# A change to a kernel

A Trainium2 kernel in raw Bass. Each change is traced through the code before it is run; then its result is given, and at the end why.

## The inputs

From the reference program:

~~~python
kernel_name = 'mk_xattn_seq_d1_seqx_r4_9cd3ae'
~~~

The reference program's inputs, by name, type and shape:

~~~text
x: float32 [8, 256, 512]
ctx_2048: float32 [8, 256, 512]
mask_BxS2_bf1: bool [8, 256]
L0_xattn_ln1_w: float32 [512]
L0_xattn_ln1_b: float32 [512]
L0_xattn_q_w: float32 [512, 512]
L0_xattn_q_b: float32 [512]
L0_xattn_k_w: float32 [512, 512]
L0_xattn_k_b: float32 [512]
L0_xattn_v_w: float32 [512, 512]
L0_xattn_v_b: float32 [512]
L0_xattn_cproj_w: float32 [512, 512]
L0_xattn_cproj_b: float32 [512]
L0_xattn_ln2_w: float32 [512]
L0_xattn_ln2_b: float32 [512]
L0_xattn_fc_w: float32 [512, 2048]
L0_xattn_fc_b: float32 [2048]
L0_xattn_proj_w: float32 [2048, 512]
L0_xattn_proj_b: float32 [512]
~~~

## The kernel

This version passes the check below. Parts that the changes do not touch are left out, as marked.

~~~python
import numpy as np
import concourse.bass as bass
from concourse import mybir
from contextlib import ExitStack
fp32 = mybir.dt.float32
fp32r = mybir.dt.float32r
bf16 = mybir.dt.bfloat16
fp16 = mybir.dt.float16
u8 = mybir.dt.uint8
ALU = mybir.AluOpType
ACT = mybir.ActivationFunctionType
AX = mybir.AxisListType
def xattn_kernel(nc, x, ctx_in, mask, ln1_w, ln1_b, q_w, q_b, k_w, k_b, v_w, v_b, c_w, c_b,
                 ln2_w, ln2_b, fc_w, fc_b, proj_w, proj_b, out):
    B, LQ, D = x.shape
    LK = ctx_in.shape[1]
    H, HD = 16, 32
    INNER = fc_w.shape[1]
    P = 128
    KT = D // P
    TT = LQ // P
    KC = LK // P
    GH = P // HD
    NG = H // GH
    GROUPS = B * NG
    FT = INNER // P
    CH = 4
    CW = CH * P
    CHUNKS = B * LQ // CW
    VW = 1 + 3 * HD
    VW_LO = 1 + 2 * HD
    SCALE = float(HD) ** -0.5
    EPS = 1e-5
    PSHIFT = 7.5
    MASKED = float(2.0 ** 127)
    MAXROWS = 3 * HD + 1
    SUBROWS = 3 * HD + 3
    SCALE32 = float(np.float32(SCALE))
    ctx = ExitStack()
    with ctx:
        def sb(name, shape, dt, offset):
            return nc.alloc_sbuf_tensor_at(name, shape, dt, offset=offset)
        BASE = 16512
        KB = 1024
        hidden = sb("hidden", [P, B * TT, D], fp32, BASE)
        C0 = BASE + 32 * KB
        ident = sb("ident", [P, P], fp32, C0)
        cols = sb("cols", [P, 6 * KT + FT], fp32, C0 + 512)
        maskcol = sb("maskcol", [P, B * KC], fp32, C0 + 704)
        maskcol_raw = sb("maskcol_raw", [P, B * KC], u8, C0 + 768)
        stats = sb("stats", [P, 2, 6], fp32, C0 + 800)
        mv = sb("mv", [P, 2, 2], fp32, C0 + 864)
        rstd = sb("rstd", [P, 2], fp32, C0 + 896)
        mhalf = sb("mhalf", [P, 2], fp32, C0 + 928)
        vareps = sb("vareps", [P, 2], fp32, C0 + 960)
        maskbias = sb("maskbias", [P, KC], fp32, C0 + 992)
        scratch = sb("scratch", [P, 1], fp32, C0 + 1024)
        act_scratch = sb("act_scratch", [P, 1], fp32, C0 + 672)
        R0 = C0 + 1056
        w_att = sb("w_att", [P, 4, 2, KT, D], fp32r, R0)
        w_att_raw = sb("w_att_raw", [P, 4, 2, KT, D], fp32, R0)
        A1 = R0 + 64 * KB
        stacks = sb("stacks", [P, H, 2, LQ], fp32r, A1)
        qst, kst = stacks[:, :, 0], stacks[:, :, 1]
        A2 = A1 + 32 * KB
        att_t = sb("att_t", [P, 2, KT, LQ], fp32r, A2)
        p32 = sb("p32", [P, 2, 2 * LQ], fp32, A2 + 8 * KB)
        p_hi = sb("p_hi", [P, 6, 2 * LQ], fp16, A2 + 12 * KB)
        p_lo = sb("p_lo", [P, 6, 2 * LQ], fp16, A2 + 18 * KB)
        VB = H * VW * 2
        A3 = R0 + 131 * KB
        xs = sb("xs", [P, 2, KT, LQ], fp32r, A3)
        cs = sb("cs", [P, 2, KT, LK], fp32r, A3 + 8 * KB)
        ctx_sb = sb("ctx_sb", [P, KC, D], fp32, A3 + 16 * KB)
        xn = sb("xn", [P, 2, TT, D // 2], fp32, A3 + 20 * KB)
        x_t = sb("x_t", [P, KT, LQ], fp32, A3 + 20 * KB)
        qk = sb("qk", [P, 4, LQ], fp32r, A3 + 24 * KB)
        v32 = sb("v32", [P, KC, D], fp32, A3 + 28 * KB)
        A4 = A3 + 32 * KB
        att = sb("att", [P, TT, D], fp32, A4)
        vb_bc = sb("vb_bc", [P, D], fp32, A4 + 4 * KB)
        cb_bc = sb("cb_bc", [P, D], fp32, A4 + 6 * KB)
        A5 = A4 + 8 * KB
        negm = sb("negm", [P, TT, GH], fp32, A5)
        m12 = sb("m12", [P, TT, 3 * GH], fp32r, A5 + 32)
        rl = sb("rl", [P, TT, H], fp32, A5 + 160)
# ... lines 87 to 92 stand in the diff
        w_mlp_raw = [sb(f"w_mlp_raw{i}", [P, 4, D], fp32, R0 + 8 * KB * i) for i in range(FT)]
        y_hi = sb("y_hi", [P, KT, CW], fp32r, A3)
        y_lo = sb("y_lo", [P, KT, CW], fp32r, A3 + 8 * KB)
        yn = sb("yn", [P, 2, D], fp32, A3 + 16 * KB)
        y_t = sb("y_t", [P, KT, CW], fp32, A3 + 20 * KB)
        h32 = sb("h32", [P, 2, CW], fp32, A3 + 28 * KB)
# ... lines 99 to 117 stand in the diff
            v1_cast v_cast v_rest v_split v_added max_taken m_hi_done m_lo_done pv_taken att_normed hidden_added
            ln_stats ln_mv ln_var ln_rstd x_normed cb_added x_hi_done x_lo_done ctx_hi_done ctx_lo_done
            qk_stored stack_filled0 stack_filled1 m_stored
            w2_hi w2_lo fc_mm proj_mm y_tr y_affine y_normed y_hi_done y_lo_done h_done h_hi_done h_lo_done
            pb_loaded pb_added out_added y_stats y_mv y_var y_rstd""".split()
        s = {n: ctx.enter_context(nc.semaphore(n)) for n in names}
        wqk_loaded = [ctx.enter_context(nc.semaphore(f"wqk_loaded{c}")) for c in range(NG)]
        wv_loaded = [ctx.enter_context(nc.semaphore(f"wv_loaded{h}")) for h in range(2)]
        w2_loaded = [ctx.enter_context(nc.semaphore(f"w2_loaded{i}")) for i in range(FT)]
        stack_filled = [s["stack_filled0"], s["stack_filled1"]]
        SMALL = 2 * 16
        FILLS = (4 + 1) * 16
        def wait(eng, sem, value):
            if not isinstance(value, int) or value > 0:
                eng.wait_ge(s[sem] if isinstance(sem, str) else sem, value)
        def batch(b):
            return not isinstance(b, int) or 0 <= b < B
        def group(G):
            return not isinstance(G, int) or 0 <= G < GROUPS
        USES = [("qk", 3, 3), ("ctx", 0, 1), ("m", 1, 1), ("ctx", 1, 1), ("c", 1, -2),
                ("qk", 0, 4), ("att", 0, -1), ("m", 2, 2), ("att", 1, -1), ("qk", 1, 5),
                ("v", 0, 1), ("m", 3, 3), ("v", 1, 1), ("qk", 2, 6), ("m", 0, 4),
                ("c", 0, -1), ("x", 0, 2), ("x", 1, 2)]
        def p_slot(g, u):
            return (g % 2) * 2 + u if u < 2 else 2 + u
        def emptied(it, kind, n, off):
            if kind in ("qk", "m"):
                G = it * NG + off
                if not group(G):
                    return None
                return ("qk_lo_done", (G + 1) * 2) if kind == "qk" else ("mrow_ready", G + 1)
            b = it + off
            if not batch(b) or (kind == "ctx" and isinstance(b, int) and b == 0):
                return None
            return {"v": ("v_added", b * 2 + (n + 1)), "att": ("att_lo_done", b * 2 + (n + 1)),
                    "c": ("hidden_added", b * 2 + (n + 1)), "x": (("x_affine_act", "x_affine_dve")[n], b * 2 + 2),
                    "ctx": ("ctx_lo_done", b * 2 + (n + 1))}[kind]
        def use_of(kind, n):
            return [u[:2] for u in USES].index((kind, n))
        def bank_of(it, kind, n):
            k = use_of(kind, n)
            for back in range(k - 2, k - 2 - 2 * len(USES), -2):
                before = emptied(it + back // len(USES), *USES[back % len(USES)])
                if before:
                    wait(nc.tensor, *before)
                    break
            return psum[:, MS + k % 2, :]
        def ctx_bank(b, j):
            return psum[:, PV + j, :] if isinstance(b, int) and b == 0 else in_bank("ctx", j)
        def in_bank(kind, n):
            return psum[:, MS + use_of(kind, n) % 2, :]
        def iterations(eng, step, first=None):
            if first:
                first()
            for it in range(-2, 2):
                step(it, it % 2)
            with eng.Fori(1, B // 2 - 1) as pair:
                for q in range(2):
                    step(pair * 2 + q, q)
            for it in range(B - 2, B + 2):
                step(it, it % 2)
        def chunks(eng, body):
            body(0, True)
            with eng.Fori(1, CHUNKS - 1) as c:
                body(c, False)
            body(CHUNKS - 1, False)
        def has_next(c):
            return not isinstance(c, int) or c < CHUNKS - 1
        def hidden_tile(j):
            if isinstance(j, int):
                return hidden[:, j, :]
            return hidden[:, bass.ds(j, 1), :].rearrange("p o d -> p (o d)")
        def fills_upto(G, parity):
# ... lines 191 to 195 left out
        def _(sp):
            def address_follows():
                sp.wait_ge(s["pool_consts"], 1)
# ... lines 199 to 216 left out
            def load_small(dst, src, sem):
                with nc.allow_non_contiguous_dma(reason="per-partition vectors, a few KB"):
# ... lines 219 to 238 left out
            sp.wait_ge(s["mask_ready"], 1)
            sp.wait_ge(s["pool_consts"], 5)
# ... lines 241 to 249 left out
            def store_maxima(it, off):
                G = it * NG + off
                if group(G):
                    slot = slice(GH * (off % NG), GH * (off % NG) + GH)
                    address_follows()
                    wait(sp, "mrow_ready", G + 1)
                    sp.dma_start(qst[3 * HD:3 * HD + 3, slot, :].bitcast(fp32),
                                 mrow[:, :].bitcast(fp32)).then_inc(s["m_stored"], 16)
            def fill_stacks(it, off):
# ... lines 259 to 262 left out
                slot = slice(GH * (off % NG), GH * (off % NG) + GH)
                b = it + off // NG
                if isinstance(G, int) and G == 0:
                    sp.wait_ge(s["mask_stored"], 16)
                address_follows()
                wait(sp, "st_mm", (G - 3) * 4)
                row = mask_rows[b:b + 1] if isinstance(b, int) else mask_rows[bass.ds(b, 1)]
                sp.dma_start(stacks[3 * HD:3 * HD + 1, slot, :, :].bitcast(fp32),
                             row.rearrange("b (o n) q -> b o n q", o=1).to_broadcast([1, GH, 2, LK])).then_inc(filled, 16)
                address_follows()
                wait(sp, "qk_stored", (G + 1) * 16)
                by_dim = qk_rows[off % 2].rearrange("(h d) f -> d h f", h=GH)
                for r, first in ((1, QHI), (2, QLO)):
                    sp.dma_start(stacks[HD * r:HD * r + HD, slot, :, :].rearrange("d h n q -> d h (n q)").bitcast(fp32),
                                 by_dim[:, :, first * LQ:(first + 2) * LQ]).then_inc(filled, 16)
                for n, part in enumerate((QHI, KHI)):
                    sp.dma_start(stacks[0:HD, slot, n, :].bitcast(fp32),
                                 by_dim[:, :, part * LQ:(part + 1) * LQ]).then_inc(filled, 16)
                if isinstance(G, int) and G == 0:
                    wait(sp, "x_loaded", 16)
                    sp.dma_start(hidden[:, TT:2 * TT, :], x_rows(x, 1)).then_inc(s["x_loaded"], 16)
                    load_qk_piece(3)
                    load_small(maskcol_raw[:, :], mask.rearrange("b (c p) -> p (b c)", p=P), "maskcol_loaded")
                if isinstance(G, int) and G == 1:
                    wait(sp, "ctx_tr", 2)
                    sp.dma_start(ctx_sb[:, :, :], x_rows(ctx_in, 1)).then_inc(s["ctx_loaded"], 16)
                    sp.dma_start(w_att_raw[:, 3, 1, :, :], c_w.rearrange("(k p) n -> p k n", p=P)).then_inc(s["wc_loaded"], 16)
                if isinstance(G, int) and G == GROUPS - 1:
                    wait(sp, "qk_proj", GROUPS)
                    wait(sp, "v_proj", B * 2)
                    for i in range(6):
                        load_tile(i)
            def step(it, q):
                store_qk(it, 3)
                load_x(it, 2)
                store_maxima(it, 1)
                fill_stacks(it, 3)
                load_ctx(it, 2)
                store_qk(it, 4)
                store_maxima(it, 2)
                fill_stacks(it, 4)
                store_qk(it, 5)
                fill_stacks(it, 5)
                store_maxima(it, 3)
                store_qk(it, 6)
                store_maxima(it, 4)
                fill_stacks(it, 6)
            def load_tile(i):
                sp.dma_start(w_mlp_raw[i][:, 1, :].rearrange("p (k f) -> p k f", k=KT),
                             fc_w[:, i * P:(i + 1) * P].rearrange("(k p) f -> p k f", p=P)).then_inc(w2_loaded[i], 16)
                sp.dma_start(w_mlp_raw[i][:, 3, :], proj_w[i * P:(i + 1) * P, :]).then_inc(w2_loaded[i], 16)
            iterations(sp, step)
            wait(sp, "c_proj", B * 2)
            sp.dma_start(pb_bc[:, :], proj_b.rearrange("(o n) -> o n", o=1).to_broadcast([P, D])).then_inc(s["pb_loaded"], 16)
            for i in range(6, FT):
                load_tile(i)
            def store(c, first):
                for t in range(CH):
                    wait(sp, "out_added", c * CH + (t + 1))
                    address_follows()
                    rows = out_rows(c * CH + t)
                    src = hidden[:, c * CH + t, :] if isinstance(c, int) else hidden[:, bass.ds(c * CH + t, 1), :].rearrange("p o d -> p (o d)")
                    sp.dma_start(rows, src).then_inc(s["out_stored"], 16)
            def out_rows(j):
                flat = out.rearrange("b (t p) d -> (b t) p d", p=P)
                return flat[j] if isinstance(j, int) else flat[bass.ds(j, 1)].rearrange("o p d -> (o p) d")
            chunks(sp, store)
            sp.wait_ge(s["out_stored"], 16 * B * TT)
        @block.gpsimd
        def _(pool):
            def small(dst, src, sem):
                with nc.allow_non_contiguous_dma(reason="per-partition vectors, a few KB"):
                    pool.dma_start(dst, src).then_inc(s[sem], 16)
            def column(v):
# ... lines 337 to 342 stand in the diff
                               base=0, pattern=[[-1, P]], channel_multiplier=1).then_inc(s["ident_ready"], 1)
            pool.memset(mhalf[:, :], -0.5).then_inc(s["pool_consts"], 1)
            pool.wait_ge(s["pool_consts"], 1)
            pool.memset(m12[:, :, :].bitcast(fp32), 0.0).then_inc(s["pool_consts"], 1)
            for tile in vparts[0] + vparts[1]:
                ins = pool.memset(tile[:, :, 0:1], 1.0)
            ins.then_inc(s["pool_consts"], 1)
            pool.memset(maskrow[:, 0, :], 1.0).then_inc(s["pool_consts"], 1)
            pool.wait_ge(s["pool_consts"], 4)
            pool.memset(kst[3 * HD:3 * HD + 3, :, :].bitcast(fp32), 1.0).then_inc(s["pool_consts"], 1)
            pool.wait_ge(s["pool_consts"], 5)
            def inverse_std(b, n, var_sem, out_sem):
                wait(pool, var_sem, b + 1)
                pool.tensor_tensor(rstd[:, 0:n], vareps[:, 0:n], mhalf[:, 0:n], ALU.pow).then_inc(s[out_sem], 1)
            def first():
                inverse_std(0, TT, "ln_var", "ln_rstd")
                small(vb_bc[:, :], repeated(v_b), "small_loaded")
                small(cb_bc[:, :], repeated(c_b), "small_loaded")
                for h in range(2):
                    pool.wait_ge(s["w_hi_act"], h + 1)
                    cut = slice(2 * h, 2 * h + 2)
                    pool.tensor_tensor(w_att[:, 2, 1, cut, :], w_att_raw[:, 2, 1, cut, :], w_att[:, 2, 0, cut, :].bitcast(fp32),
                                       ALU.subtract).then_inc(s["w_lo_v"], 1)
                for dst, src in ((cols[:, LN2W:LN2W + KT], ln2_w), (cols[:, LN2B:LN2B + KT], ln2_b),
                                 (cols[:, FCB:FCB + FT], fc_b)):
                    small(dst, column(src), "mlp_columns_loaded")
            def split_c_weight():
                pool.wait_ge(s["w_hi_act"], 3)
                pool.tensor_tensor(w_att[:, 3, 1, :, :], w_att_raw[:, 3, 1, :, :], w_att[:, 3, 0, :, :].bitcast(fp32),
                                   ALU.subtract).then_inc(s["w_lo_pool"], 1)
            def x_inverse_std(it, off):
                b = it + off
                if batch(b) and not (isinstance(b, int) and b == 0):
                    inverse_std(b, TT, "ln_var", "ln_rstd")
            def normalise(it, off, t):
                b = it + off
                if batch(b):
                    wait(pool, "pv_taken", (b + 1) * 16)
                    a = att[:, t, :].rearrange("p (h d) -> p h d", h=H)
                    pool.tensor_tensor(a, a, rl[:, t, :].rearrange("p (h o) -> p h o", o=1).to_broadcast([P, H, HD]),
                                       ALU.mult).then_inc(s["att_normed"], 1)
            def low_p(it, off, u):
                G = it * NG + off
                if group(G):
                    wait(pool, "p_hi_done", (G * 4) + (u + 1))
                    wait(pool, "pv_mm", (G - 1 if u < 2 else G) * 2)
                    slot = p_slot(off, u)
                    pool.tensor_tensor(p_lo[:, slot, :], p32[:, u % 2, :], p_hi[:, slot, :],
                                       ALU.subtract).then_inc(s["p_lo_done"], 1)
            def add_c_bias(it, off, t):
                b = it + off
                if batch(b):
                    if isinstance(b, int) and b == 0:
                        split_c_weight() if t == 0 else None
                        wait(pool, "small_loaded", SMALL)
                    wait(pool, "x_normed", (b + 1) * 2)
                    h = hidden_tile(b * TT + t)
                    pool.tensor_tensor(h, h, cb_bc[:, :], ALU.add).then_inc(s["cb_added"], 1)
            def step(it, q):
                low_p(it, 0, 0)
                normalise(it, -1, 0)
                low_p(it, 0, 1)
                normalise(it, -1, 1)
                low_p(it, 0, 2)
                low_p(it, 0, 3)
                add_c_bias(it, 0, 1)
                after(it, 0)
                low_p(it, 1, 0)
                low_p(it, 1, 1)
                low_p(it, 1, 2)
                low_p(it, 1, 3)
                after(it, 1)
                low_p(it, 2, 0)
# ... lines 416 to 448 left out
        def _(act):
            act.wait_ge(s["ident_ready"], 1)
# ... lines 451 to 479 left out
            def exps(it, off, u):
# ... lines 481 to 485 left out
                if off % NG == 0 and u == 0:
                    wait(act, "maskbias_ready", it + off // NG + 1)
                wait(act, "st_mm", n + 1)
                wait(act, "p_lo_done", n - 1)
                act.activation(p32[:, u % 2, :], psum[:, ST + kc, :], ACT.Exp, bias=maskbias[:, kc:kc + 1], scale=SCALE32)
                wait(act, "pv_mm", (G - 1 if u < 2 else G) * 2)
                act.activation(p_hi[:, p_slot(off, u), :], psum[:, ST + kc, :], ACT.Exp, bias=maskbias[:, kc:kc + 1],
# ... lines 493 to 525 left out
            def maxima_out(it, off):
                G = it * NG + off
                if group(G):
                    wait(act, "m_tr", G + 1)
                    wait(act, "m_stored", G * 16)
                    act.activation(mrow[:, :], in_bank("m", off % NG)[0:3 * GH, 0:LQ], ACT.Copy).then_inc(s["mrow_ready"], 1)
# ... lines 532 to 559 left out
            def mask_columns(it, off):
                b = it + off
                if batch(b):
                    if isinstance(b, int) and b == 0:
                        act.wait_ge(s["mask_ready"], 3)
                    wait(act, "p_hi_done", b * 16)
                    cut = slice(b * KC, (b + 1) * KC) if isinstance(b, int) else bass.ds(b * KC, KC)
                    act.activation(maskbias[:, :], maskcol[:, cut], ACT.Copy).then_inc(s["maskbias_ready"], 1)
# ... lines 568 to 614 left out
            def gelu(F, f):
                wait(act, "fc_mm", F + 1)
                wait(act, "h_lo_done", F - 1)
                act.activation(h32[:, f % 2, :], psum[:, FC + f % 2, :], ACT.Gelu_apprx_tanh,
                               bias=cols[:, FCB + f:FCB + f + 1]).then_inc(s["h_done"], 1)
            def after(it, g):
                if not isinstance(it, int):
                    return
                if (it, g) == (B - 1, 2):
                    act.wait_ge(s["mlp_columns_loaded"], 3 * 16)
                    wait(act, "x_lo_done", B)
                    wait(act, "qk_stored", GROUPS * 16)
# ... lines 627 to 647 left out
        def _(dve):
# ... lines 649 to 654 left out
            def first():
                statistics(0, [t for t in range(TT)], "ln_stats", "ln_mv", "ln_var")
                dve.wait_ge(s["maskrow_loaded"], 16)
                dve.tensor_scalar(maskrow[:, 1, :], mrow_raw[:, :], MASKED, -MASKED, ALU.mult, ALU.add).then_inc(s["mask_ready"], 1)
# ... lines 659 to 669 left out
            def mask_columns():
                dve.wait_ge(s["maskcol_loaded"], 16)
                dve.tensor_scalar(maskcol[:, :], maskcol_raw[:, :], SCALE32 * MASKED, -SCALE32 * MASKED,
                                  ALU.mult, ALU.add).then_inc(s["mask_ready"], 1)
                dve.wait_ge(s["mask_ready"], 2)
                dve.tensor_scalar_add(maskcol[:, :], maskcol[:, :], PSHIFT).then_inc(s["mask_ready"], 1)
            def maximum(it, off, h):
# ... lines 677 to 682 left out
                dve.tensor_reduce(out=negm[:, :, h:h + 1], in_=psum[:, MX + h % 2, :].rearrange("p (t k) -> p t k", t=TT),
                                  axis=AX.X, op=ALU.max, negate=True).then_inc(s["max_taken"], 1)
            def split_maxima(it, off):
# ... lines 686 to 690 left out
                dve.tensor_copy(m12[:, :, GH:2 * GH], negm[:, :, :]).then_inc(s["m_hi_done"], 1)
                wait(dve, "m_hi_done", G + 1)
                dve.tensor_tensor(m12[:, :, 2 * GH:3 * GH], negm[:, :, :], m12[:, :, GH:2 * GH].bitcast(fp32),
# ... lines 694 to 747 left out
            def third_part(it, q, off, kc):
                b = it + off
                if batch(b):
                    wait(dve, "v_cast", b * 2 + (kc + 1))
                    part = vparts[(q + off) % 2][kc]
                    dve.tensor_tensor(part[:, :, 1 + 2 * HD:VW], v32[:, kc, :].rearrange("p (h d) -> p h d", h=H),
# ... lines 754 to 798 left out
            def products_out(it, off, t):
# ... lines 800 to 806 left out
                rows = psum[:, PV + t, 0:GH * VW].rearrange("p (h c) -> p h c", c=VW)
                h0 = GH * g
                dve.tensor_reduce(out=att[:, t, h0 * HD:(h0 + GH) * HD].rearrange("p (h d) -> p h d", h=GH),
                                  in_=rows[:, :, 1:VW].rearrange("p h (s d) -> p h d s", s=3),
                                  axis=AX.X, op=ALU.add).then_inc(s["pv_taken"], 1)
                dve.reciprocal(rl[:, t, h0:h0 + GH], rows[:, :, 0]).then_inc(s["pv_taken"], 1)
# ... lines 813 to 881 left out
                wait(dve, "y_affine", (c + 1) * CH * KT)
                wait(dve, "fc_mm", c * FT)
                for k in range(KT):
                    dve.tensor_copy(y_hi[:, k, :], y_t[:, k, :]).then_inc(s["y_hi_done"], 1)
                    wait(dve, "y_hi_done", c * KT + (k + 1))
                    dve.tensor_tensor(y_lo[:, k, :], y_t[:, k, :], y_hi[:, k, :].bitcast(fp32),
                                      ALU.subtract).then_inc(s["y_lo_done"], 1)
            def split_h(F, f):
                wait(dve, "h_done", F + 1)
                wait(dve, "proj_mm", (F - 1) * CH)
                dve.tensor_copy(h_hi[:, f % 2, :], h32[:, f % 2, :]).then_inc(s["h_hi_done"], 1)
                wait(dve, "h_hi_done", F + 1)
                dve.tensor_tensor(h_lo[:, f % 2, :], h32[:, f % 2, :], h_hi[:, f % 2, :].bitcast(fp32),
                                  ALU.subtract).then_inc(s["h_lo_done"], 1)
            def after(it, g):
                if not isinstance(it, int):
                    return
                if (it, g) == (B - 2, 3):
                    wait(dve, "hidden_added", CH)
                    wait(dve, "ln_rstd", B)
                    wait(dve, "x_normed", B * 2)
                    ln2_stats(0)
                if it == B - 1:
                    if g < 3:
                        ln2_norm(g, g)
                    if g < 3:
                        ln2_stats(g + 1)
                    if g == 2:
                        weights(0)
                    if g == 3:
                        ln2_norm(3, 3)
                        weights(1)
                        split_y(0)
                if (it, g) == (B, 1):
                    weights(2)
                    wait(dve, "att_tr", B * 2)
                    split_h(0, 0)
                    weights(3)
            def prologue():
                first()
                in_steps.append(True)
            iterations(dve, step, prologue)
            def add_out(c):
                for t in range(CH):
                    wait(dve, "proj_mm", (c + 1) * FT * CH - CH + (t + 1))
                    wait(dve, "pb_added", c * CH + (t + 1))
                    h = hidden_tile(c * CH + t)
                    dve.tensor_tensor(h, psum[:, ACC[t], :], h, ALU.add).then_inc(s["out_added"], 1)
            wait(dve, "hidden_added", B * 2)
            def body(c, first):
                for i in range(FT):
                    if first and i + 4 < FT:
                        weights(i + 4)
                    if i < FT - 1:
                        split_h(c * FT + (i + 1), i + 1)
                    elif has_next(c):
                        split_y(c + 1)
                        add_out(c)
                        split_h(c * FT + FT, 0)
                    if has_next(c):
                        for t in range(CH):
                            if i == 3 * t + 1:
                                ln2_stats(c * CH + (CH + t))
                            if i == 3 * t + 2:
                                ln2_norm(c * CH + (CH + t), t)
            chunks(dve, body)
            add_out(CHUNKS - 1)
        @block.tensor
        def _(pe):
            def three_passes(out_ap, pairs):
                n = len(pairs)
                for i, (a_hi, a_lo, b_hi, b_lo) in enumerate(pairs):
                    nc.tensor.matmul(out_ap, a_hi, b_hi, start=(i == 0), stop=False)
# ... lines 955 to 961 stand in the diff
                    return
                if u == 0:
                    wait(pe, "m_stored", (G + 1) * 16)
                wait(pe, "p_hi_done", G * 4 + u - 1)
                kc = u % KC
                for hh in range(2):
                    h = GH * (off % NG) + 2 * (u // 2) + hh
                    ins = nc.tensor.matmul(psum[:, ST + kc, hh * LQ:(hh + 1) * LQ],
                                           kst[0:SUBROWS, h, kc * P:(kc + 1) * P], qst[0:SUBROWS, h, :],
                                           start=True, stop=True)
                ins.then_inc(s["st_mm"], 1)
            def scores(it, off, hh):
                G = it * NG + off
                if not group(G):
                    return
                if hh == 0:
                    wait(pe, stack_filled[off % 2], fills_upto(G, off % 2))
                    wait(pe, "pool_consts", 5)
                h = GH * (off % NG) + hh
                wait(pe, "max_taken", G * 4 + (hh - 1))
                for t in range(TT):
                    ins = nc.tensor.matmul(psum[:, MX + hh % 2, t * LK:(t + 1) * LK],
                                           qst[0:MAXROWS, h, t * P:(t + 1) * P], kst[0:MAXROWS, h, :],
                                           start=True, stop=True)
                ins.then_inc(s["max_mm"], 1)
            def project_qk(it, off):
                G = it * NG + off
                if not group(G):
                    return
                b = it + off // NG
                first = isinstance(G, int) and G == 0
                wait(pe, "ctx_lo_done", (b + 1) * 2)
                if first:
                    pe.wait_ge(s["w_lo_dve"], 1)
                else:
                    wait(pe, "x_lo_done", b + 1)
                if isinstance(G, int) and 0 < G < NG:
                    pe.wait_ge(s["w_lo_dve"], 2 * G + 2)
                bank = bank_of(it, "qk", off % NG)
# ... lines 1001 to 1006 stand in the diff
                                       [(w_att[:, n, 0, k, c0:c0 + P], w_att[:, n, 1, k, c0:c0 + P],
                                         src[:, 0, k, :], src[:, 1, k, :]) for k in range(KT)])
                ins.then_inc(s["qk_proj"], 1)
            def project_v(it, off, t):
                if not batch(it + off):
                    return
                wait(pe, "w_lo_v", 2)
                bank = bank_of(it, "v", t)
                three_passes(bank, [(cs[:, 0, k, t * P:(t + 1) * P], cs[:, 1, k, t * P:(t + 1) * P],
                                     w_att[:, 2, 0, k, :], w_att[:, 2, 1, k, :]) for k in range(KT)]).then_inc(s["v_proj"], 1)
            def project_c(it, off, t):
                b = it + off
                if not batch(b):
                    return
                wait(pe, "att_lo_done", (b + 1) * 2)
                wait(pe, "w_lo_pool", 1)
                bank = bank_of(it, "c", t)
                three_passes(bank, [(att_t[:, 0, k, t * P:(t + 1) * P], att_t[:, 1, k, t * P:(t + 1) * P],
                                     w_att[:, 3, 0, k, :], w_att[:, 3, 1, k, :]) for k in range(KT)]).then_inc(s["c_proj"], 1)
            def turn(bank, piece, done):
                for i in range(2):
                    for t in range(TT):
                        ins = nc.tensor.transpose(bank[:, i * LQ + t * P:i * LQ + (t + 1) * P], piece(i, t), ident[:, :])
                ins.then_inc(s[done], 1)
            def transpose_ctx(it, off, j):
                b = it + off
                if batch(b) and not (isinstance(b, int) and b == 0):
                    wait(pe, "ctx_loaded", (b + 1) * 16)
                    turn(bank_of(it, "ctx", j), lambda i, t: ctx_sb[:, t, (2 * j + i) * P:(2 * j + i + 1) * P], "ctx_tr")
            def transpose_x(it, off, j):
                b = it + off
                if batch(b) and not (isinstance(b, int) and b == 0):
                    wait(pe, "x_normed", (b + 1) * 2)
                    turn(bank_of(it, "x", j), lambda i, t: xn[:, j, t, i * P:(i + 1) * P], "x_tr")
            def transpose_att(it, off, j):
                b = it + off
                if batch(b):
                    wait(pe, "att_normed", (b + 1) * 2)
                    turn(bank_of(it, "att", j), lambda i, t: att[:, t, (2 * j + i) * P:(2 * j + i + 1) * P], "att_tr")
            def values(it, q, off, t):
                G, g = it * NG + off, off % NG
                if not group(G):
                    return
                b = it + off // NG
                v = vparts[(q + off // NG) % 2]
                wait(pe, "p_lo_done", (G + 1) * 4)
                wait(pe, "v_split", (b + 1) * 2)
                wait(pe, "pv_taken", (G - 1) * 4 + (2 * t + 2))
                for hh in range(GH):
                    o = psum[:, PV + t, hh * VW:(hh + 1) * VW]
                    for kc in range(KC):
                        slot = p_slot(g, (hh // 2) * 2 + kc)
                        cut = slice((hh % 2) * LQ + t * P, (hh % 2) * LQ + (t + 1) * P)
                        nc.tensor.matmul(o, p_hi[:, slot, cut], v[kc][:, GH * g + hh, :],
                                         start=(kc == 0), stop=False)
                        ins = nc.tensor.matmul(o[:, 0:VW_LO], p_lo[:, slot, cut], v[kc][:, GH * g + hh, 0:VW_LO],
                                               start=False, stop=(kc == KC - 1))
                ins.then_inc(s["pv_mm"], 1)
            def transpose_max(it, off):
                G = it * NG + off
                if not group(G):
                    return
                wait(pe, "m_lo_done", G + 1)
                bank = bank_of(it, "m", off % NG)
                for t in range(TT):
                    ins = nc.tensor.transpose(bank[0:3 * GH, t * P:(t + 1) * P], m12[:, t, :].bitcast(fp32), ident[:, :])
                ins.then_inc(s["m_tr"], 1)
            def after(it, g):
                if not isinstance(it, int):
                    return
                if (it, g) == (B - 1, 2):
                    wait(pe, "max_taken", GROUPS * 4)
                    transpose_y(0, 0, 0)
                    transpose_y(0, 1, 1)
                if (it, g) == (B - 1, 3):
                    transpose_y(0, 2, 2)
                    transpose_y(0, 3, 3)
                if (it, g) == (B, 0):
# ... lines 1085 to 1107 stand in the diff
                values(it, q, 0, 0)
                values(it, q, 0, 1)
                transposed_scores(it, 1, 1)
# ... lines 1111 to 1123 stand in the diff
                values(it, q, 1, 0)
                transposed_scores(it, 2, 2)
# ... lines 1126 to 1133 stand in the diff
                after(it, 2)
                project_qk(it, 6)
                transposed_scores(it, 3, 0)
                values(it, q, 2, 0)
                values(it, q, 2, 1)
                transposed_scores(it, 3, 1)
                scores(it, 5, 0)
# ... lines 1141 to 1146 stand in the diff
                transposed_scores(it, 3, 3)
                transpose_x(it, 2, 1)
                scores(it, 5, 3)
                after(it, 3)
            def fc(c, F, f):
                wait(pe, "w2_lo", f + 1)
                wait(pe, "h_done", F - 1)
                for k in range(KT):
                    wait(pe, "y_lo_done", c * KT + (k + 1))
                    w = w_mlp[f][:, :, k * P:(k + 1) * P]
                    bank = psum[:, FC + f % 2, :]
                    nc.tensor.matmul(bank, w[:, 0, :], y_hi[:, k, :], start=(k == 0), stop=False)
                    nc.tensor.matmul(bank, w[:, 0, :], y_lo[:, k, :], start=False, stop=False)
                    ins = nc.tensor.matmul(bank, w[:, 1, :], y_hi[:, k, :], start=False, stop=(k == KT - 1))
                ins.then_inc(s["fc_mm"], 1)
            def proj(c, F, f):
                wait(pe, "h_lo_done", F + 1)
                if isinstance(F, int) and F == 0:
                    wait(pe, "p_hi_done", GROUPS * 4)
                    wait(pe, "hidden_added", B * 2)
                for t in range(CH):
                    if f == 0:
                        wait(pe, "out_added", (c - 1) * CH + (t + 1))
                    cut = slice(t * P, (t + 1) * P)
                    acc = psum[:, ACC[t], :]
                    nc.tensor.matmul(acc, h_hi[:, f % 2, cut], w_mlp[f][:, 2, :], start=(f == 0), stop=False)
                    nc.tensor.matmul(acc, h_hi[:, f % 2, cut], w_mlp[f][:, 3, :], start=False, stop=False)
                    nc.tensor.matmul(acc, h_lo[:, f % 2, cut], w_mlp[f][:, 2, :], start=False,
                                     stop=(f == FT - 1)).then_inc(s["proj_mm"], 1)
            def transpose_y(c, j, t):
                wait(pe, "y_normed", j + 1)
                wait(pe, "y_affine", (j - 1) * KT)
                for k in range(KT):
# ... lines 1180 to 1185 stand in the diff
                wait(pe, "x_normed", 2)
                for j in range(2):
                    turn(psum[:, MS + use_of("x", j) % 2, :], lambda i, t: xn[:, j, t, i * P:(i + 1) * P], "x_tr")
            iterations(pe, step, first)
            def body(c, first):
                for i in range(FT):
                    if i < FT - 1 and not (first and i == 0):
                        fc(c, c * FT + (i + 1), i + 1)
                    if has_next(c) and i % 3 == 0 and 3 <= i <= 12:
                        t = i // 3 - 1
                        transpose_y(c + 1, c * CH + (CH + t), t)
                    proj(c, c * FT + i, i)
                if has_next(c):
                    fc(c + 1, c * FT + FT, 0)
            chunks(pe, body)
_INS = ["x", "ctx_2048", "mask_BxS2_bf1"] + ["L0_xattn_" + n for n in (
    "ln1_w", "ln1_b", "q_w", "q_b", "k_w", "k_b", "v_w", "v_b", "cproj_w", "cproj_b",
    "ln2_w", "ln2_b", "fc_w", "fc_b", "proj_w", "proj_b")]
_OUTS = [((8, 256, 512), "float32")]
def kernel(**inputs):
    import numpy as _np
    import concourse.bacc as _bacc
    from concourse import mybir as _mybir
    from concourse.bass_utils import run_bass_kernel_spmd as _run
    nc = _bacc.Bacc("TRN2", target_bir_lowering=False, num_devices=1)
    arrays, args = {}, []
    for name in _INS:
        a = _np.ascontiguousarray(inputs[name])
        if a.dtype == _np.bool_:
            a = a.view(_np.uint8)
        arrays[f"in_{name}_dram"] = a
        args.append(nc.dram_tensor(f"in_{name}_dram", a.shape, _mybir.dt.from_np(a.dtype), kind="ExternalInput").ap())
    for i, (shape, dtype) in enumerate(_OUTS):
        dt = _mybir.dt.from_np(_np.dtype(dtype))
        args.append(nc.dram_tensor(f"out_{i}_dram", shape, dt, kind="ExternalOutput").ap())
    xattn_kernel(nc, *args)
    r = _run(nc, [arrays], core_ids=[0])
    got = tuple(r.results[0][f"out_{i}_dram"] for i in range(len(_OUTS)))
    return got[0]
~~~

## The check

Each version is built for the chip and then run in the instruction-level simulator with its race detector on. The run must end, and the outputs must be finite and agree with the reference within bounds. A version can fail by a data race, a semaphore race, a deadlock, NaN or inf, wrong values, a read of memory that it has not written, or a refusal by the build. The simulator fills memory that was never written with NaN and refuses most reads of bytes that still belong to an earlier tile.

## Change 1, to the kernel above

~~~diff
--- before.py
+++ after.py
@@ -87,6 +87,7 @@
         mrow = sb("mrow", [3 * GH, LQ], fp32r, A2 + 24 * KB + 3 * VB)
         vparts = [[sb(f"vparts{q}{kc}", [P, H, VW], bf16, at) for kc, at in enumerate(pair)]
                   for q, pair in enumerate(((A2 + 24 * KB, A2 + 24 * KB + VB), (A2 + 24 * KB + 2 * VB, A5 + 288)))]
+        spark = sb("spark", [P, P], bf16, A5 + 288 + VB)
         maskrow = sb("maskrow", [B, 2, LK], fp32, A4)
         mrow_raw = sb("maskrow_raw", [B, LK], u8, A4 + 2 * KB)
         w_mlp = [sb(f"w_mlp{i}", [P, 4, D], fp32r, R0 + 8 * KB * i) for i in range(FT)]
@@ -99,19 +100,20 @@
         h_hi = sb("h_hi", [P, 2, CW], fp32r, A3 + 32 * KB)
         h_lo = sb("h_lo", [P, 2, CW], fp32r, A3 + 36 * KB)
         pb_bc = sb("pb_bc", [P, D], fp32, A3 + 40 * KB)
-        assert A3 + 42 * KB <= 229344 and A5 + 288 + VB <= 229344 and A2 + 25 * KB + 3 * VB <= A3
+        assert A3 + 42 * KB <= 229344 and A5 + 288 + VB + 2 * P <= 229344 and A2 + 25 * KB + 3 * VB <= A3
         mask_rows = nc.dram_tensor("mask_rows", [B, 2, LK], fp32, kind="Internal").ap()
         qk_rows = nc.dram_tensor("qk_rows", [2, P, 4 * LQ], fp32, kind="Internal").ap()
         LN1W, LN1B, QB, KB_, LN2W, LN2B, FCB = [KT * i for i in range(7)]
         psum = ctx.enter_context(nc.psum_tensor("psum", [P, 8, 512], fp32))
         ST, MX, PV, MS = 0, 2, 4, 6
+        SPARE = GH * VW
         QLO, KHI, QHI, KLO = range(4)
         HIGH, LOW = (QHI, KHI), (QLO, KLO)
         ACC, FC, TR = (0, 1, 6, 7), 2, 4
         def turned(c, t):
             return psum[:, (FC if isinstance(c, int) and c == 0 else TR) + t % 2, :]
         names = """x_loaded ctx_loaded ln1_loaded qkb_loaded small_loaded mlp_columns_loaded mask_stored out_stored
-            ident_zero ident_ready pool_consts mask_ready maskbias_ready
+            ident_zero ident_ready spark_ready pool_consts mask_ready maskbias_ready
             maskrow_loaded maskcol_loaded wk0_loaded wc_loaded w_hi_qk w_hi_act w_lo_dve w_lo_v w_lo_pool
             qk_proj x_tr ctx_tr max_mm st_mm pv_mm m_tr att_tr v_proj c_proj
             x_affine_act x_affine_dve qk_hi_done qk_lo_done p_hi_done p_lo_done mrow_ready att_hi_done att_lo_done
@@ -337,6 +339,7 @@
                 return v.rearrange("(k p) -> p k", p=P)
             def repeated(v):
                 return v.rearrange("(o n) -> o n", o=1).to_broadcast([P, D])
+            pool.memset(spark[:, :], 1.0).then_inc(s["spark_ready"], 1)
             pool.memset(ident[:, :], 0.0).then_inc(s["ident_zero"], 1)
             pool.wait_ge(s["ident_zero"], 1)
             pool.affine_select(out=ident[:, :], in_=ident[:, :], compare_op=ALU.not_equal, fill=1.0,
@@ -955,7 +958,10 @@
                     nc.tensor.matmul(out_ap, a_hi, b_lo, start=False, stop=False)
                     ins = nc.tensor.matmul(out_ap, a_lo, b_hi, start=False, stop=(i == n - 1))
                 return ins
-            pe.wait_ge(s["ident_ready"], 1)
+            pe.wait_ge(s["spark_ready"], 1)
+            def keep_warm(n):
+                for _ in range(n):
+                    nc.tensor.matmul(psum[:, PV, SPARE:512], spark[:, :], spark[:, 0:512 - SPARE], start=True, stop=True)
             def transposed_scores(it, off, u):
                 G = it * NG + off
                 if not group(G):
@@ -1001,6 +1007,7 @@
                 c0 = P * (off % NG)
                 for n, src in ((1, cs), (0, xs)) if first else ((0, xs), (1, cs)):
                     if first and n == 0:
+                        keep_warm(12)
                         wait(pe, "x_lo_done", 1)
                         pe.wait_ge(s["w_lo_dve"], 2)
                     ins = three_passes(bank[:, n * LQ:(n + 1) * LQ],
@@ -1085,23 +1092,30 @@
                     fc(0, 0, 0)
                 if (it, g) == (B, 1):
                     fc(0, 1, 1)
+            def warm_ahead(it, counts):
+                if isinstance(it, int):
+                    keep_warm(counts.get(it, 0))
             def step(it, q):
                 project_qk(it, 3)
                 transpose_ctx(it, 1, 0)
                 transposed_scores(it, 0, 0)
                 transposed_scores(it, 0, 1)
+                warm_ahead(it, {8: 44})
                 values(it, q, -1, 0)
                 values(it, q, -1, 1)
                 transpose_max(it, 1)
+                warm_ahead(it, {0: 28})
                 transposed_scores(it, 0, 2)
                 transpose_ctx(it, 1, 1)
                 scores(it, 2, 0)
                 scores(it, 2, 1)
                 project_c(it, -2, 1)
+                warm_ahead(it, {0: 32, 1: 22})
                 scores(it, 2, 2)
                 scores(it, 2, 3)
                 transposed_scores(it, 0, 3)
                 after(it, 0)
+                warm_ahead(it, {-1: 18})
                 project_qk(it, 4)
                 transposed_scores(it, 1, 0)
                 transpose_att(it, -1, 0)
@@ -1111,13 +1125,16 @@
                 scores(it, 3, 0)
                 transpose_max(it, 2)
                 scores(it, 3, 1)
+                warm_ahead(it, {8: 18})
                 transpose_att(it, -1, 1)
                 transposed_scores(it, 1, 2)
                 scores(it, 3, 2)
                 after(it, 1)
+                warm_ahead(it, {-1: 38})
                 project_qk(it, 5)
                 scores(it, 3, 3)
                 transposed_scores(it, 1, 3)
+                warm_ahead(it, {7: 72})
                 transposed_scores(it, 2, 0)
                 project_v(it, 1, 0)
                 transposed_scores(it, 2, 1)
@@ -1126,8 +1143,10 @@
                 transpose_max(it, 3)
                 values(it, q, 1, 1)
                 transposed_scores(it, 2, 3)
+                warm_ahead(it, {-1: 20})
                 scores(it, 4, 0)
                 scores(it, 4, 1)
+                warm_ahead(it, {-1: 78})
                 project_v(it, 1, 1)
                 scores(it, 4, 2)
                 scores(it, 4, 3)
@@ -1141,6 +1160,7 @@
                 scores(it, 5, 1)
                 transpose_max(it, 4)
                 project_c(it, -1, 0)
+                warm_ahead(it, {-1: 28})
                 transpose_x(it, 2, 0)
                 scores(it, 5, 2)
                 transposed_scores(it, 3, 2)
@@ -1180,6 +1200,8 @@
                     ins = nc.tensor.transpose(turned(c, t)[:, k * P:(k + 1) * P], yn[:, t % 2, k * P:(k + 1) * P], ident[:, :])
                 ins.then_inc(s["y_tr"], 1)
             def first():
+                keep_warm(36)
+                pe.wait_ge(s["ident_ready"], 1)
                 wait(pe, "ctx_loaded", 16)
                 for j in range(2):
                     turn(psum[:, PV + j, :], lambda i, t: ctx_sb[:, t, (2 * j + i) * P:(2 * j + i + 1) * P], "ctx_tr")
~~~

### Trace

1. Hunks in order.
   - A new bf16 tile `spark` [128,128] goes at A5 + 288 + VB, and the space assert grows by 2 * P.
   - `SPARE = GH * VW` is a new constant, and `spark_ready` is a new semaphore.
   - Pool memsets `spark` before `ident`.
   - PE's opening wait moves from `ident_ready` to `spark_ready`.
   - `keep_warm(n)` writes `psum[:, PV, SPARE:512]`, which is bank 4.
   - `project_qk` gains `keep_warm(12)` for G = 0.
   - `step` gains `warm_ahead` at its = -1, 0, 1, 7 and 8.
   - `first` gains `keep_warm(36)` and then the `ident_ready` wait.

2. Space, in bytes. BASE = 16512, C0 = 49280, R0 = 50336, A3 = 50336 + 134144 = 184480, A4 = 217248, A5 = 225440. VB = 16 * 97 * 2 = 3104. `spark` starts at 228832 and ends at 229088, below 229344. `vparts[1][1]` ends exactly at 228832. `pb_bc` ends at A3 + 42 KB = 227488. No printed tile lies over `spark`, so no later write spoils it.

3. Is the operand shape legal? SPARE = 4 * 97 = 388, so the output has 124 fp32 columns, bytes 1552 to 2047 of one bank. The moving operand `spark[:, 0:124]` has 124 columns and the stationary one has 128. Both are bf16 in SBUF. This is a legal matmul.

4. Is `spark` written before its first read? Pool does `pool.memset(spark[:, :], 1.0).then_inc(s["spark_ready"], 1)`, and PE waits `spark_ready` >= 1 before `first` runs. The increment sits on the memset itself. One producer and one value leave no ambiguity.

5. Did the identity lose its guard? The first transpose is the `turn` in `first`. Between `keep_warm(36)` and that turn stands `pe.wait_ge(s["ident_ready"], 1)`. Every later transpose follows on the same queue, so the moved wait still covers all of them.

6. Does `start=True` break a group? The Trainium skill's PSUM page says it clears the written bits over the whole bank in the touched quadrants, but leaves the data. In `values`, each group opens and closes inside one call, and no `keep_warm` sits inside the call. The one inside `project_qk` falls between the n = 1 and n = 0 groups, whose bank is MS. No partial sum in bank 4 is open, so accumulation is unharmed.

7. The harder question is who else touches bank 4. Two readers exist. For batch 0, `ctx_bank` gives `psum[:, PV + j, :]` to the context evacuation. From group 0 on, `products_out` on the Vector engine reads `psum[:, PV + t, 0:GH * VW]`. The spare columns are disjoint from the second reader's columns. The PSUM page says that disjoint columns of one bank and quadrant still collide when TensorE writes while another engine reads. Each site therefore needs an order against these readers.

8. `keep_warm(36)` in `first` precedes every use of bank 4. A reader waits on `ctx_tr`, which a later PE instruction raises, and matmuls complete in order. That site closes.

9. it = -1, count 18. `first` has transposed the context for j = 0 into bank 4. In `turn`, i = 1, t = 1 writes columns 384 to 511, so the full bank holds live data. PE then waits only for `x_normed` >= 2. Step -2 has no valid group or batch for PE, and in step -1 `transpose_ctx(-1, 1, 0)` is batch 0 and skipped. The 18 matmuls come next, before `project_qk(-1, 4)` with its `wait(pe, "ctx_lo_done", (b + 1) * 2)`. They write columns 388 to 511 of the context data. The only possible protection is that both splits of j = 0 precede the second `x_normed`. Those lines are left out, so this site stays open.

10. `keep_warm(12)` in `project_qk` comes after the `ctx_lo_done` >= 2 wait. The 38, 20, 78 and 28 of it = -1 come after it too. At it = 0 the 28 and the 32 come after it, and `values(0, q, -1, t)` has G = -1 and does nothing. No product exists in bank 4 yet. These close.

11. it = 1, count 22. PE runs `values(1, q, -1, 0)` with G = 3, t = 0: it waits `pv_taken` >= 10, writes bank 4, and raises `pv_mm` to 7. The Vector engine may read bank 4 from then on, and its completion would show as `pv_taken` >= 14. PE's later waits before the 22 are these:
    - `values` t = 1 waits `pv_taken` >= 12, which covers group 2 only.
    - `transpose_max(1, 1)` waits `m_lo_done` >= 6.
    - `transposed_scores(1, 0, 2)` waits `p_hi_done` >= 17.
    - `transpose_ctx(1, 1, 1)` waits `ctx_loaded` >= 48 and, through `bank_of`, `mrow_ready` >= 6.
    - `scores(1, 2, 0)` and `scores(1, 2, 1)` wait `max_taken` >= 23 and 24, the maxima of group 5.
    - `project_c(1, -2, 1)` has b = -1 and returns at once.
    
    None of these is `pv_taken` >= 14. Group 5's maxima and split do not depend on group 3's products. Only a Vector order with `products_out` of group 3 before `split_maxima` of group 5 would cover the site, and that order is left out. The next PE wait on `pv_taken` is >= 14, in `values(1, q, 0, 0)`, after the 22.

12. it = 7, count 72. The last writer of bank 4 is `values(7, q, 0, 0)`, G = 28, whose read completes at `pv_taken` >= 114. PE's later Vector waits reach `max_taken` >= 126 in `scores(7, 3, 3)`, which is `maximum` of group 31, h = 1. That score is issued after `values`, but no printed line says that the Vector read precedes the maximum that it waits for.

13. it = 8, count 44. Group 30's t = 0 read is waited for (`pv_taken` >= 122) by `values(8, q, -1, 0)`, which follows the 44 matmuls. Before them stands `transpose_y(0, 3, 3)` with `y_normed` >= 4, raised late in Vector step 7 through `ln2_norm(3, 3)` in `after`. This probably follows group 30's products.

14. it = 8, count 18. `transpose_att(8, -1, 0)` waits `att_normed` >= 16. Pool raises that after `wait(pool, "pv_taken", (b + 1) * 16)` = 128, so all 32 groups are taken. This site closes through a real chain.

15. Is a hang possible? `keep_warm` waits on nothing and increments nothing. Pool's extra memset waits on nothing. No cycle is added, and later counts are unchanged. `products_out` reads none of the spare columns of a product bank, so the ones-products do not reach the output through it; the context data of step 9 are apart.

16. Weighing. Space, operand rules, initialisation, groups and progress all close. What remains is bank 4 written with no wait of its own. At it = -1 the write even overlaps bytes of the transposed context. At it = 1 it follows group 3's products with no printed wait for their reader. Sites 9, 11, 12 and 13 would all need favourable unseen Vector order. The forecast is a PSUM race on bank 4, met first at it = -1 if that order is missing and otherwise at it = 1. A pass remains quite possible, since `x_normed` and the Vector step order may close these sites.

Verdict before the run: it fails with a data race (chance of passing: 45 in 100).

### Result

The version failed with a data race.

~~~text
PsumBankConflict: PSUM bank conflict (core 0): PE WRITE(psum) and the earlier Activation READ(psum) both use PSUM bank 4, partitions 0-31, and nothing orders them: the earlier instruction is Activation instruction #2 and engine PE is only synchronized with Activation instructions through #0.
Prior Instruction I-1499 : ACT Activation wait:S[ctx_tr]>=1 out=[dt.float32r@cs_70_set:[[2048, 128], [1, 512]]] in=[dt.float32@psum_set+2048:[[4096, 128], [1, 512]], 0, 1, 0] func=ActivationFunctionType.Copy  update:S[ctx_hi_done]++1
Current Instruction I-4789 :  PE Matmult out=[dt.float32@psum_set+2436:[[4096, 128], [1, 124]]] in=[dt.bfloat16@spark_87_set:[[128, 128], [1, 124]], dt.bfloat16@spark_87_set:[[128, 128], [1, 128]]] start_tensor_calc=True stop_tensor_calc=True tile_size=(128, 128) tile_position=(0, 0) 
~~~

## Trying a fix

Step 9 found this fault: the 18 matmuls at it = -1 write from psum_set+2436, which is 4 * 512 + 388, while Activation instruction #2 reads bank 4 from +2048 behind `ctx_tr` >= 1. PE knows Activation only through #0. The repair needs `ctx_lo_done` >= 1 there, and `pv_taken` waits at steps 11 to 13.

~~~diff
--- before.py
+++ after.py
@@ -1093,7 +1093,8 @@
                 if (it, g) == (B, 1):
                     fc(0, 1, 1)
-            def warm_ahead(it, counts):
-                if isinstance(it, int):
-                    keep_warm(counts.get(it, 0))
+            def warm_ahead(it, counts, sem="pv_taken", value=0):
+                if isinstance(it, int) and it in counts:
+                    wait(pe, sem, value)
+                    keep_warm(counts[it])
             def step(it, q):
                 project_qk(it, 3)
@@ -1101,5 +1102,5 @@
                 transposed_scores(it, 0, 0)
                 transposed_scores(it, 0, 1)
-                warm_ahead(it, {8: 44})
+                warm_ahead(it, {8: 44}, value=(GROUPS - 2) * 4 + 2)
                 values(it, q, -1, 0)
                 values(it, q, -1, 1)
@@ -1111,13 +1112,14 @@
                 scores(it, 2, 1)
                 project_c(it, -2, 1)
-                warm_ahead(it, {0: 32, 1: 22})
+                warm_ahead(it, {0: 32})
                 scores(it, 2, 2)
                 scores(it, 2, 3)
                 transposed_scores(it, 0, 3)
                 after(it, 0)
-                warm_ahead(it, {-1: 18})
+                warm_ahead(it, {-1: 18}, "ctx_lo_done", 1)
                 project_qk(it, 4)
                 transposed_scores(it, 1, 0)
                 transpose_att(it, -1, 0)
+                warm_ahead(it, {1: 22}, value=(NG - 1) * 4 + 2)
                 values(it, q, 0, 0)
                 values(it, q, 0, 1)
@@ -1135,5 +1137,5 @@
                 scores(it, 3, 3)
                 transposed_scores(it, 1, 3)
-                warm_ahead(it, {7: 72})
+                warm_ahead(it, {7: 72}, value=(GROUPS - NG) * 4 + 2)
                 transposed_scores(it, 2, 0)
                 project_v(it, 1, 0)
~~~

The low split of context half 0 likely reads bank 4 after the Activation copy, so `ctx_lo_done` >= 1 orders both reads before the 18. The `pv_taken` waits are 14, 114 and 122. The 22 move directly before `values(1, q, 0, 0)`, which waits for 14 anyway, and the 44 stand before a wait for 122. Only the wait for 114 could stall on an unseen Vector order, which is unlikely. No count or space total changes. Chance of passing: 88 in 100.

The patched version passed the check.

The pass confirms that `ctx_lo_done` >= 1 cures the named fault; the patched version was not run on a chip. The line that raises `ctx_lo_done` is left out, so that it follows the Activation copy rests on the pass and not on printed code. The cause's "The repair needs" goes too far for the `pv_taken` waits: the message named only the site at it = -1, and no run tested them alone. Their counts are the ones that `values` itself waits for before it writes bank 4 again, but the order they add may be superfluous. That the wait for 114 does not stall rests on left-out Vector lines and on the pass. The 22 lose their place before `scores(1, 2, 2)`, and the 18, 44 and 72 may now wait.

## Why change 1 failed

The rule that decides the case is that PE and another engine must be ordered per bank and quadrant, whichever columns they touch; it is in the message and on the Trainium skill's PSUM page. Before the change, PE's next write to bank 4 came well after the `ctx_lo_done` wait in `project_qk`, and `emptied` names that semaphore as the one that frees a context bank.

A chip could be harmed: overlap raises `PSUM_COLLISION`, and a matmul before the copy overwrites context columns 388 to 511. Whether that timing occurs was not tested.

The trace in hindsight. The forecast was right, and step 9 decided it. Step 7 is false in "Two readers exist": `turned` also puts the y transposes of later chunks in bank 4 (`TR` = 4). Step 11 is false in "`mrow_ready` >= 6": `bank_of(1, "ctx", 1)` goes from index 3 back to `("ctx", 0, 1)`, giving `ctx_lo_done` >= 5. Its list also omits `qk_lo_done` >= 16 and the `stack_filled` wait, so its "Only a Vector order" is not supported: those waits might cover the read too, and the lines that would tell are left out.

Two slips change no conclusion. Step 6 puts the `project_qk` groups in bank `MS`, but `use_of("qk", 0)` is 5, which gives bank `MS` + 1. Step 9 says that step -2 has no valid batch, but `transpose_x(-2, 2, j)` has b = 0, a valid batch that the second test skips.

Step 9's doubt is settled: `x_normed` did not cover the read. Whether the sites of steps 11, 12 and 13 raced in the failing version stays open, because the run stopped at the first conflict. The patched version no longer depends on the answer: each of the three now follows its own `pv_taken` wait, for 14, 114 and 122.

To carry over. When filler matmuls are added that write a PSUM bank in use, find for each site the PE wait that covers, directly or through other engines, the last access by another engine to the same quadrants of that bank. Disjoint columns give no protection.
